# A change to a kernel

A Trainium2 kernel in raw Bass. Each change is traced through the code before it is run; then its result is given, and at the end why.

## The kernel

This version passes the check below.

~~~python
from contextlib import ExitStack
import concourse.bass as bass
from concourse import mybir
F32 = mybir.dt.float32
F32R = mybir.dt.float32r
ALU = mybir.AluOpType
ACT = mybir.ActivationFunctionType
AX_X = mybir.AxisListType.X
P = 128
GROUP = 8
WARM = (9, 3, 2, 9, 4, 4, 0, 6)
def adaln_ffn(nc, x, cond, W0, b0, W1, b1, W2, b2, weight, bias_k, W_base, b_base, A_w, B_w,
              router_w, cores, out):
    BATCH, CH, D = x.shape
    KC = W2.shape[1]
    O = W_base.shape[0]
    E, R, _ = cores.shape
    SPT = P // CH
    TILES = BATCH * CH // P
    GROUPS = TILES // GROUP
    DC = D // P
    OH = O // 2
    SM = R + E
    COLS = (OH + SM, OH)
    SCALING = 2.0
    AC = 8
    STACK = 3 * KC
    assert E * R == P and O % 2 == 0 and D % P == 0 and TILES % GROUP == 0 and BATCH == P
    HIGH, MIDDLE, LOW, BIAS = 0, 32, 64, 96
    YBUFS = 4
    NBIAS = 5
    x_t = x.rearrange("(g j s) c d -> g j (s c) d", j=GROUP, s=SPT)
    out_t = out.rearrange("(g j s) c d -> g j (s c) d", j=GROUP, s=SPT)
    with ExitStack() as ctx:
        def sb(name, shape, dt=F32):
            return ctx.enter_context(nc.sbuf_tensor(name, shape, dt))
        def ps(name, shape):
            return ctx.enter_context(nc.psum_tensor(name, shape, F32))
        def sem(name):
            return ctx.enter_context(nc.semaphore(name))
        ident = sb("ident", [P, P])
        ones_r = sb("ones_r", [P, P], F32R)
        gelu_one = sb("gelu_one", [P, 1])
        cond_sb = sb("cond_sb", [P, P])
        condT = sb("condT", [P, P])
        W0_sb = sb("W0_sb", [P, P])
        W1_sb = sb("W1_sb", [P, P])
        W2_sb = sb("W2_sb", [P, KC])
        b0_col = sb("b0_col", [P, 1])
        b1_col = sb("b1_col", [P, 1])
        b2_bc = sb("b2_bc", [P, KC])
        h1T = sb("h1T", [P, P])
        h2T = sb("h2T", [P, P])
        clog = sb("clog", [P, KC])
        cnmax = sb("cnmax", [P, 1])
        cexp = sb("cexp", [P, KC])
        csum = sb("csum", [P, 1])
        crinv = sb("crinv", [P, 1])
        att = sb("att", [P, KC])
        att_h = sb("att_h", [P, KC], F32R)
        att3 = sb("att3", [P, 3, KC])
        attS = sb("attS", [STACK, P], F32R)
        kw = sb("kw", [KC, CH + 1, CH])
        kw_h = sb("kw_h", [KC, CH + 1, CH], F32R)
        kw_l = sb("kw_l", [KC, CH + 1, CH], F32R)
        kwS = sb("kwS", [STACK, CH + 1, CH], F32R)
        ablk = sb("ablk", [P, TILES, SPT, CH])
        aggb_hl = sb("aggb_hl", [P, 2, CH], F32R)
        aggb_col = sb("aggb_col", [P, TILES])
        bias_rows = sb("bias_rows", [P, TILES * P])
        Wb_sb = sb("Wb_sb", [P, O // P, D])
        ar_sb = sb("ar_sb", [SM, D])
        Bw_sb = sb("Bw_sb", [P, O // P, R])
        bb_row = sb("bb_row", [1, O])
        cores_sb = sb("cores_sb", [P, R])
        WT_h = sb("WT_h", [P, DC, 2, COLS[0]], F32R)
        WT_l = sb("WT_l", [P, DC, 2, COLS[0]], F32R)
        wsum_s = sb("wsum_s", [P, SM])
        wsum_parts = sb("wsum_parts", [P, O // P, DC])
        scrap = sb("scrap", [P, O // P, P])
        scrap_ar = sb("scrap_ar", [SM, D])
        wsum_col = sb("wsum_col", [P, O // P])
        wsum_a = sb("wsum_a", [SM, 1])
        wsum_hl = sb("wsum_hl", [O // P, 2, P], F32R)
        bb_hl = sb("bb_hl", [1, 2, O], F32R)
        core_h = sb("core_h", [P, BIAS], F32R)
        core_l = sb("core_l", [P, BIAS], F32R)
        tail_w = sb("tail_w", [P, O], F32R)
        x_sb = sb("x_sb", [P, GROUP, D])
        yT_h = sb("yT_h", [P, YBUFS, DC, P], F32R)
        yT_l = sb("yT_l", [P, YBUFS, DC, P], F32R)
        small = sb("small", [P, SM])
        nmax = sb("nmax", [P, 1])
        eprob = sb("eprob", [P, E])
        esum = sb("esum", [P, 1])
        rinv = sb("rinv", [P, 1])
        z = sb("z", [P, E, R])
        zT_h = sb("zT_h", [P, P], F32R)
        zT_l = sb("zT_l", [P, P], F32R)
        tail_s = sb("tail_s", [P, 2, P], F32R)
        out_sb = sb("out_sb", [P, GROUP, O])
        pm = [ps("pm0", [P, 2, 512]), ps("pm1", [P, 2, 512])]
        pq = ps("pq", [P, 2, 512])
        px = ps("px", [P, 512])
        pz = ps("pz", [P, 512])
        agg_banks = [pq[:], pm[1][:], pm[0][:], pq[:]]
        w_banks = [pm[0][:, 0], pm[0][:, 1], pm[1][:, 0], pm[1][:, 1]]
        arT = pz[:, P:P + DC * SM]
        bwT = pm[1][0:R, 1]
        wsumT = pm[1][0:O // P, 0, 0:P]
        wsum_bc = pz[:, 0:SM]
        def pm_of(g, j):
            return pq if last_tile(g, j) else pm[j % 2]
        def pzT(g, j):
            return (px if last_tile(g, j) else pz)[:, 0:P]
        def pmT(g, j):
            return (px if last_tile(g, j) else pz)[0:BIAS, P:2 * P]
        def yT_bank(g, j):
            return pq[:, 1] if is_tile(g, j, 1) else px[:]
        ld_cond, ld_w0, ld_w1, ld_w2 = sem("ld_cond"), sem("ld_w0"), sem("ld_w1"), sem("ld_w2")
        ld_b0, ld_b1, ld_b2, ld_kw = sem("ld_b0"), sem("ld_b1"), sem("ld_b2"), sem("ld_kw")
        ld_ar, ld_bw, ld_bb = sem("ld_ar"), sem("ld_bw"), sem("ld_bb")
        ld_wb = [sem(f"ld_wb{k}") for k in range(DC)]
        ld_cores = sem("ld_cores")
        ld_x = [sem(f"ld_x{j}") for j in range(GROUP)]
        stored = [sem(f"stored{j}") for j in range(GROUP)]
        rows_back = sem("rows_back")
        tail_rows = sem("tail_rows")
        ones_set, zeros_set, ablk_zero_d, ablk_zero_p = (
            sem("ones_set"), sem("zeros_set"), sem("ablk_zero_d"), sem("ablk_zero_p"))
        ident_ok, tail_s_set = sem("ident_ok"), sem("tail_s_set")
        condT_ps, condT_ok = sem("condT_ps"), sem("condT_ok")
        h1_ps, h1_ok, h2_ps, h2_ok = sem("h1_ps"), sem("h1_ok"), sem("h2_ps"), sem("h2_ok")
        clog_ps, clog_ok, cnmax_ok, cexp_ok = sem("clog_ps"), sem("clog_ok"), sem("cnmax_ok"), sem("cexp_ok")
        crinv_ok, att_ok, att3_ok, attT_ps, attS_ok = (
            sem("crinv_ok"), sem("att_ok"), sem("att3_ok"), sem("attT_ps"), sem("attS_ok"))
        kw_h_ok, kw_l_ok, kwS_back = sem("kw_h_ok"), sem("kw_l_ok"), sem("kwS_back")
        aggw_ps, ablk_a, ablk_d = sem("aggw_ps"), sem("ablk_a"), sem("ablk_d")
        aggb_ps, aggb_hl_ok, aggb_col_ok = sem("aggb_ps"), sem("aggb_hl_ok"), sem("aggb_col_ok")
        arT_ps, arT_h_ok, arT_l_ok = sem("arT_ps"), sem("arT_h_ok"), sem("arT_l_ok")
        wT_ps, wT_h_ok, wT_l_ok = sem("wT_ps"), sem("wT_h_ok"), sem("wT_l_ok")
        wsum_parts_ok, wsum_last_ok, wsum_a_ok, wsum_col_ok, wsum_ps = (
            sem("wsum_parts_ok"), sem("wsum_last_ok"), sem("wsum_a_ok"), sem("wsum_col_ok"), sem("wsum_ps"))
        wsum_h_ok, wsum_l_ok, wsum_s_ok = sem("wsum_h_ok"), sem("wsum_l_ok"), sem("wsum_s_ok")
        bb_h_ok, bb_l_ok = sem("bb_h_ok"), sem("bb_l_ok")
        bwT_ps, bwT_h_ok, bwT_l_ok = sem("bwT_ps"), sem("bwT_h_ok"), sem("bwT_l_ok")
        core_h_ok, core_l_ok = sem("core_h_ok"), sem("core_l_ok")
        yT_ps, yT_h_ok, yT_l_ok = sem("yT_ps"), sem("yT_h_ok"), sem("yT_l_ok")
        u_ps = sem("u_ps")
        small_ok, nmax_ok, eprob_ok, rinv_ok, z_ok = (
            sem("small_ok"), sem("nmax_ok"), sem("eprob_ok"), sem("rinv_ok"), sem("z_ok"))
        zT_ps, zT_h_ok, zT_l_ok = sem("zT_ps"), sem("zT_h_ok"), sem("zT_l_ok")
        mT_ps, mT_h_ok, mT_l_ok = sem("mT_ps"), sem("mT_h_ok"), sem("mT_l_ok")
        brow_ok = sem("brow_ok")
        tail_ps = [sem("tail_ps0"), sem("tail_ps1")]
        final_ok = [sem("final_ok0"), sem("final_ok1")]
        block = ctx.enter_context(nc.Block())
        def tile_of(g, j):
            return g * GROUP + j
        def nth_of_parity(g, j):
            return g * (GROUP // 2) + j // 2
        def wait_past(eng, semaphore, n):
            if not (isinstance(n, int) and n <= 0):
                eng.wait_ge(semaphore, n)
        def back(g, j, n):
            return (g, j - n) if j >= n else (g - 1, j - n + GROUP)
        def ahead(g, j, n):
            return (g, j + n) if j + n < GROUP else (g + 1, j + n - GROUP)
        def real(g, j):
            return not isinstance(g, int) or 0 <= tile_of(g, j) < TILES
        def is_tile(g, j, t):
            return isinstance(g, int) and tile_of(g, j) == t
        def first(g, j):
            return is_tile(g, j, 0)
        def last_tile(g, j):
            return is_tile(g, j, TILES - 1)
        def run(eng, step, closing=None):
            for j in range(GROUP):
                step(0, j)
            with eng.Fori(1, GROUPS - 1) as g:
                for j in range(GROUP):
                    step(g, j)
            for j in range(GROUP - 2 if closing else GROUP):
                step(GROUPS - 1, j)
            if closing:
                closing(*((GROUPS - 1, GROUP - n) for n in (3, 2, 1)))
        @block.sync
        def _(sp):
            def load_wb(k):
                sp.dma_start(Wb_sb[:, :, k * P:(k + 1) * P],
                             W_base[:, k * P:(k + 1) * P].rearrange("(c p) d -> p c d", p=P)).then_inc(ld_wb[k], 16)
            def stack_kw(n, part):
                sp.dma_start(kwS[n * KC:(n + 1) * KC].bitcast(F32), part[:].bitcast(F32)).then_inc(kwS_back, 16)
            def load_x(g, j):
                sp.dma_start(x_sb[:, j, :], x_t[g, j]).then_inc(ld_x[j], 16)
            sp.dma_start(cond_sb[:], cond).then_inc(ld_cond, 16)
            sp.dma_start(W0_sb[:], W0).then_inc(ld_w0, 16)
            sp.dma_start(kw[:, 0:CH, :], weight.rearrange("k o i one -> k o (i one)")).then_inc(ld_kw, 16)
            sp.dma_start(kw[:, CH, :], bias_k).then_inc(ld_kw, 16)
            sp.dma_start(W1_sb[:], W1).then_inc(ld_w1, 16)
            load_wb(0)
            load_wb(1)
            sp.wait_ge(kw_h_ok, 1)
            stack_kw(0, kw_h)
            stack_kw(1, kw_h)
            sp.wait_ge(kw_l_ok, 1)
            stack_kw(2, kw_l)
            load_wb(2)
            load_wb(3)
            load_x(0, 0)
            load_x(0, 1)
            load_x(0, 2)
            load_x(0, 3)
            sp.wait_ge(zeros_set, 1)
            sp.wait_ge(bb_l_ok, 1)
            sp.dma_start(tail_w[BIAS + 3:BIAS + NBIAS, :].bitcast(F32),
                         bb_hl[:].rearrange("p r o -> p (r o)").bitcast(F32)).then_inc(tail_rows, 16)
            sp.wait_ge(aggb_hl_ok, 2)
            for r, part in enumerate((0, 1, 0)):
                sp.dma_start(bias_rows[BIAS + r:BIAS + r + 1, :],
                             aggb_hl[:, part, :].bitcast(F32)).then_inc(rows_back, 16)
            load_x(0, 4)
            sp.wait_ge(wsum_h_ok, 1)
            sp.wait_ge(wsum_l_ok, 1)
            for r, part in enumerate((0, 0, 1)):
                sp.dma_start(tail_w[BIAS + r:BIAS + r + 1, :].bitcast(F32),
                             wsum_hl[:, part, :].bitcast(F32)).then_inc(tail_rows, 16)
            for j in range(5, GROUP):
                load_x(0, j)
            def store(g, j):
                n = nth_of_parity(g, j)
                if last_tile(g, j):
                    for h in range(2):
                        cols = slice(h * OH, (h + 1) * OH)
                        sp.wait_ge(final_ok[j % 2], n + h + 1)
                        sp.dma_start(out_t[g, j][:, cols], out_sb[:, j, cols]).then_inc(stored[j], 16)
                else:
                    sp.wait_ge(final_ok[j % 2], n + 1)
                    sp.dma_start(out_t[g, j], out_sb[:, j, :]).then_inc(stored[j], 16)
            def step(g, j):
                if real(g, j):
                    store(g, j)
                    if real(g + 1, j):
                        sp.wait_ge(yT_ps, tile_of(g, j) + 1)
                        load_x(g + 1, j)
            run(sp, step)
            for j in range(GROUP):
                sp.wait_ge(stored[j], 16 * (GROUPS + (1 if j == GROUP - 1 else 0)))
        @block.gpsimd
        def _(pool):
            pool.memset(ident[:], 0.0).then_inc(ident_ok, 1)
            pool.wait_ge(ident_ok, 1)
            pool.affine_select(out=ident[:], in_=ident[:], compare_op=ALU.not_equal, fill=1.0, base=0,
                               pattern=[[-1, P]], channel_multiplier=1).then_inc(ident_ok, 1)
            pool.dma_start(b0_col[:], b0.unsqueeze(1)).then_inc(ld_b0, 16)
            pool.dma_start(b1_col[:], b1.unsqueeze(1)).then_inc(ld_b1, 16)
            pool.dma_start(W2_sb[:], W2).then_inc(ld_w2, 16)
            pool.dma_start(b2_bc[:], b2.unsqueeze(0).to_broadcast([P, KC])).then_inc(ld_b2, 16)
            pool.wait_ge(ident_ok, 2)
            pool.memset(ablk[:, TILES // 2:TILES], 0.0).then_inc(ablk_zero_p, 1)
            pool.dma_start(ar_sb[0:R, :], A_w).then_inc(ld_ar, 16)
            pool.dma_start(ar_sb[R:SM, :], router_w).then_inc(ld_ar, 16)
            pool.dma_start(Bw_sb[:], B_w.rearrange("(c p) r -> p c r", p=P)).then_inc(ld_bw, 16)
            pool.dma_start(bb_row[:], b_base.unsqueeze(0)).then_inc(ld_bb, 16)
            pool.dma_start(cores_sb[:], cores.rearrange("e r q -> (e r) q")).then_inc(ld_cores, 16)
            pool.wait_ge(ablk_zero_p, 1)
            pool.memset(core_h[:].bitcast(F32), 0.0)
            pool.memset(core_l[:].bitcast(F32), 0.0)
            pool.memset(tail_w[:].bitcast(F32), 0.0).then_inc(zeros_set, 1)
            pool.wait_ge(zeros_set, 1)
            pool.memset(tail_s[BIAS:P].bitcast(F32), 1.0).then_inc(tail_s_set, 1)
            pool.wait_ge(tail_s_set, 1)
            pool.wait_ge(ld_bb, 16)
            pool.tensor_copy(bb_hl[0:1, 0, :], bb_row[:]).then_inc(bb_h_ok, 1)
            pool.wait_ge(bb_h_ok, 1)
            pool.tensor_tensor(bb_hl[0:1, 1, :], bb_row[:], bb_hl[0:1, 0, :].bitcast(F32),
                               ALU.subtract).then_inc(bb_l_ok, 1)
            pool.wait_ge(bb_l_ok, 1)
            pool.wait_ge(rows_back, 16 * 3)
            def bias_rows_of(g, j):
                m = tile_of(g, j)
                par = j % 2
                wait_past(pool, brow_ok, m)
                wait_past(pool, tail_ps[par], 2 * nth_of_parity(g, j))
                pool.tensor_copy(tail_s[BIAS:BIAS + 3, par, :],
                                 bias_rows[BIAS:BIAS + 3, bass.ds(m * P, P)]).then_inc(brow_ok, 1)
            for j in range(GROUP):
                bias_rows_of(0, j)
            with pool.Fori(1, GROUPS) as g:
                for j in range(GROUP):
                    bias_rows_of(g, j)
        @block.tensor
        def _(pe):
            def mix(g, j):
                t = tile_of(g, j)
                pe.wait_ge(ld_x[j], 16 * (g + 1))
                if not is_tile(g, j, 1):
                    wait_past(pe, yT_l_ok, t)
                moving = ablk[:, bass.ds(t, 1), :, :].rearrange("p t s o -> p (t s o)")
                for k in range(DC):
                    last = pe.matmul(yT_bank(g, j)[:, k * P:(k + 1) * P], x_sb[:, j, k * P:(k + 1) * P], moving,
                                     start=True, stop=True)
                last.then_inc(yT_ps, 1)
            def product(g, j, half, k0=0, k1=DC):
                par = j % 2
                if half == 0 and not last_tile(g, j):
                    wait_past(pe, final_ok[par], nth_of_parity(g, j))
                for k in range(k0, k1):
                    if first(g, j) and half == 0:
                        pe.wait_ge(wT_l_ok, k + 1)
                    for n, (s, w) in enumerate(((yT_h, WT_h), (yT_h, WT_l), (yT_l, WT_h))):
                        last = pe.matmul(pm_of(g, j)[:, half, 0:COLS[half]], s[:, j % YBUFS, k, :],
                                         w[:, k, half, 0:COLS[half]],
                                         start=(k == 0 and n == 0), stop=(k == DC - 1 and n == 2))
                if half == 0:
                    last.then_inc(u_ps, 1)
            def z_transpose(g, j):
                m = tile_of(g, j)
                pe.wait_ge(z_ok, m + 1)
                pe.transpose(pzT(g, j), z[:].rearrange("p e r -> p (e r)"), ident[:]).then_inc(zT_ps, 1)
            def core_product(g, j):
                pe.wait_ge(zT_l_ok, tile_of(g, j) + 1)
                for n, (s, w) in enumerate(((core_h, zT_h), (core_h, zT_l), (core_l, zT_h))):
                    last = pe.matmul(pmT(g, j), s[:], w[:], start=(n == 0), stop=(n == 2))
                last.then_inc(mT_ps, 1)
            def tail(g, j):
                m = tile_of(g, j)
                par = j % 2
                pe.wait_ge(mT_l_ok, m + 1)
                for half in range(2):
                    pe.matmul(pm_of(g, j)[:, half, 0:OH], tail_s[:, par, :],
                              tail_w[:, half * OH:(half + 1) * OH],
                              start=False, stop=True, skip_group_check=True).then_inc(tail_ps[par], 1)
            def keep_busy(n, bank=pq[:, 0]):
                for _ in range(n):
                    pe.transpose(bank[:, 0:P], ident[:], ident[:])
            def transposes_w(k):
                pe.wait_ge(ld_wb[k], 16)
                for c in range(O // P):
                    last = pe.transpose(w_banks[k][:, c * P:(c + 1) * P],
                                        Wb_sb[:, c, k * P:(k + 1) * P], ident[:])
                last.then_inc(wT_ps, 1)
            pe.wait_ge(ident_ok, 2)
            keep_busy(WARM[0])
            pe.wait_ge(ld_cond, 16)
            pe.transpose(pz[:, 0:P], cond_sb[:], ident[:]).then_inc(condT_ps, 1)
            keep_busy(WARM[1])
            pe.wait_ge(ld_w0, 16)
            pe.wait_ge(condT_ok, 1)
            pe.matmul(pz[:, P:2 * P], W0_sb[:], condT[:], start=True, stop=True).then_inc(h1_ps, 1)
            keep_busy(WARM[2])
            pe.wait_ge(ld_w1, 16)
            pe.wait_ge(h1_ok, 1)
            pe.matmul(pz[:, 0:P], W1_sb[:], h1T[:], start=True, stop=True).then_inc(h2_ps, 1)
            keep_busy(WARM[7])
            pe.wait_ge(ld_w2, 16)
            pe.wait_ge(h2_ok, 1)
            pe.matmul(pz[:, P:P + KC], h2T[:], W2_sb[:], start=True, stop=True).then_inc(clog_ps, 1)
            transposes_w(0)
            keep_busy(WARM[3])
            pe.wait_ge(att3_ok, 2)
            pe.transpose(pz[0:STACK, 0:P], att3[:].rearrange("p n k -> p (n k)"), ident[:]).then_inc(attT_ps, 1)
            transposes_w(1)
            pe.wait_ge(kwS_back, 16 * 3)
            pe.wait_ge(attS_ok, 1)
            for n, banks in enumerate(agg_banks):
                if n == 2:
                    keep_busy(WARM[4], px)
                    pe.wait_ge(wT_l_ok, 2)
                if n == 3:
                    pe.matmul(pz[:, 2 * P:2 * P + CH], attS[:], kwS[:, CH, :], start=True, stop=True)
                    pe.matmul(pz[0:CH, 3 * P:4 * P], kwS[:, CH, :], attS[:], start=True, stop=True)
                    keep_busy(WARM[5], px)
                    pe.wait_ge(ablk_a, 1)
                for c in range(AC):
                    last = pe.matmul(banks[0:CH, c // 4, (c % 4) * P:(c % 4 + 1) * P], kwS[:, n * AC + c, :], attS[:],
                                     start=True, stop=True)
                last.then_inc(aggw_ps, 1)
            pe.wait_ge(ablk_d, 1)
            transposes_w(2)
            transposes_w(3)
            pe.wait_ge(ld_ar, 32)
            for k in range(DC):
                last = pe.transpose(arT[:, k * SM:(k + 1) * SM], ar_sb[:, k * P:(k + 1) * P], ident[0:SM, 0:SM])
            last.then_inc(arT_ps, 1)
            keep_busy(WARM[6], px)
            pe.wait_ge(ablk_a, 3)
            pe.wait_ge(ablk_d, 2)
            mix(0, 0)
            mix(0, 1)
            pe.wait_ge(wsum_a_ok, 1)
            pe.wait_ge(arT_l_ok, 1)
            pe.matmul(wsum_bc, wsum_a[:].to_broadcast([SM, P]), ident[0:SM, 0:SM],
                      start=True, stop=True).then_inc(aggb_ps, 1)
            def transposes_bw():
                pe.wait_ge(ld_bw, 16)
                for c in range(O // P):
                    last = pe.transpose(bwT[:, c * P:(c + 1) * P], Bw_sb[:, c, :], ident[:])
                last.then_inc(bwT_ps, 1)
            def column_sums():
                pe.wait_ge(wsum_col_ok, 1)
                pe.transpose(wsumT, wsum_col[:], ident[:]).then_inc(wsum_ps, 1)
            def step(g, j):
                r = back(g, j, 1)
                if first(*r):
                    pe.wait_ge(wsum_l_ok, 1)
                    pe.wait_ge(yT_l_ok, 2)
                if first(g, j):
                    pe.wait_ge(yT_l_ok, 1)
                product(g, j, 0)
                if first(g, j):
                    transposes_bw()
                if first(*r):
                    pe.wait_ge(core_l_ok, 1)
                if real(*r):
                    core_product(*r)
                mix(*ahead(g, j, 2))
                if first(g, j):
                    column_sums()
                if first(*r):
                    pe.wait_ge(tail_rows, 64)
                if first(*r):
                    pe.wait_ge(bwT_l_ok, 1)
                product(g, j, 1, 0, 1)
                if real(*r):
                    tail(*r)
                product(g, j, 1, 1, DC)
                if first(g, j):
                    pe.wait_ge(aggb_col_ok, SPT)
                z_transpose(g, j)
            def closing(y, a, b):
                product(*a, 0)
                core_product(*y)
                product(*b, 0)
                tail(*y)
                z_transpose(*a)
                product(*a, 1)
                core_product(*a)
                z_transpose(*b)
                product(*b, 1, 0, DC // 2)
                tail(*a)
                core_product(*b)
                product(*b, 1, DC // 2, DC)
                tail(*b)
            run(pe, step, closing)
        @block.scalar
        def _(act):
            def high_yT(g, j):
                act.wait_ge(yT_ps, tile_of(g, j) + 1)
                act.activation(yT_h[:, j % YBUFS].rearrange("p c t -> p (c t)"), yT_bank(g, j), ACT.Copy).then_inc(yT_h_ok, 1)
            def exps(g, j):
                act.wait_ge(nmax_ok, tile_of(g, j) + 1)
                act.activation(eprob[:], small[:, R:SM], ACT.Exp, bias=nmax[:, 0:1],
                               accum_out=esum[:, 0:1]).then_inc(eprob_ok, 1)
            def high_zT(g, j):
                act.wait_ge(zT_ps, tile_of(g, j) + 1)
                act.activation(zT_h[:], pzT(g, j), ACT.Copy).then_inc(zT_h_ok, 1)
            def high_mT(g, j):
                act.wait_ge(mT_ps, tile_of(g, j) + 1)
                wait_past(act, tail_ps[j % 2], 2 * nth_of_parity(g, j))
                act.activation(tail_s[0:BIAS, j % 2, :], pmT(g, j), ACT.Copy).then_inc(mT_h_ok, 1)
            def high_w(k):
                act.wait_ge(wT_ps, k + 1)
                act.activation(WT_h[:, k, :, 0:OH], w_banks[k].rearrange("p (h o) -> p h o", h=2),
                               ACT.Copy).then_inc(wT_h_ok, 1)
            def block_diagonal(n, b0=0, b1=2):
                act.wait_ge(aggw_ps, n + 1)
                c0, c1 = n * AC + b0 * AC // 2, n * AC + b1 * AC // 2
                from_ps = agg_banks[n][0:CH, b0:b1].rearrange("p b (c t s) -> p t (b c) s", c=AC // 2, s=SPT)
                for s in range(SPT):
                    last = act.activation(ablk[s * CH:(s + 1) * CH, :, s, c0:c1], from_ps[:, :, :, s],
                                          ACT.Copy)
                last.then_inc(ablk_a, 1)
            act.wait_ge(ones_set, 1)
            act.activation(gelu_one[:], ones_r[:, 0:1].bitcast(F32), ACT.Gelu)
            act.wait_ge(ld_b0, 16)
            act.wait_ge(h1_ps, 1)
            act.activation(h1T[:], pz[:, P:2 * P], ACT.Gelu, bias=b0_col[:, 0:1]).then_inc(h1_ok, 1)
            act.wait_ge(ld_b1, 16)
            act.wait_ge(h2_ps, 1)
            act.activation(h2T[:], pz[:, 0:P], ACT.Gelu, bias=b1_col[:, 0:1]).then_inc(h2_ok, 1)
            act.wait_ge(cnmax_ok, 1)
            act.activation(cexp[:], clog[:], ACT.Exp, bias=cnmax[:, 0:1], accum_out=csum[:, 0:1]).then_inc(cexp_ok, 1)
            high_w(0)
            act.wait_ge(attT_ps, 1)
            act.activation(attS[:], pz[0:STACK, 0:P], ACT.Copy).then_inc(attS_ok, 1)
            high_w(1)
            act.wait_ge(ablk_zero_d, 1)
            act.wait_ge(ablk_zero_p, 1)
            block_diagonal(0)
            block_diagonal(2)
            block_diagonal(3, 0, 1)
            high_w(2)
            high_w(3)
            act.wait_ge(arT_ps, 1)
            act.activation(WT_h[:, :, 0, OH:OH + SM], arT.rearrange("p (c s) -> p c s", c=DC),
                           ACT.Copy).then_inc(arT_h_ok, 1)
            act.activation(scrap_ar[:], ar_sb[:], ACT.Copy,
                           accum_out=wsum_a[:, 0:1]).then_inc(wsum_a_ok, 1)
            high_yT(0, 0)
            high_yT(0, 1)
            act.wait_ge(ld_wb[DC - 1], 16)
            for c in range(O // P):
                act.activation(scrap[:, c, :], Wb_sb[:, c, (DC - 1) * P:DC * P], ACT.Copy,
                               accum_out=wsum_parts[:, c, DC - 1:DC]).then_inc(wsum_last_ok, 1)
            def low_rank_weights():
                act.wait_ge(bwT_ps, 1)
                act.wait_ge(zeros_set, 1)
                for row in (HIGH, MIDDLE):
                    act.activation(tail_w[row:row + R, :], bwT, ACT.Copy,
                                   scale=SCALING).then_inc(bwT_h_ok, 1)
                act.wait_ge(ld_cores, 16)
                act.activation(core_h[:].rearrange("p (n c) -> p n c", n=3)[:, :, 0:R],
                               cores_sb[:].unsqueeze(1).to_broadcast([P, 3, R]), ACT.Copy).then_inc(core_h_ok, 1)
            def step(g, j):
                r = back(g, j, 1)
                if real(*r):
                    high_zT(*r)
                    high_mT(*r)
                exps(g, j)
                if first(g, j):
                    act.wait_ge(wsum_ps, 1)
                    act.activation(wsum_hl[:, 0, :], wsumT, ACT.Copy).then_inc(wsum_h_ok, 1)
                high_yT(*ahead(g, j, 2))
                if first(g, j):
                    low_rank_weights()
            def closing(y, a, b):
                high_zT(*y)
                high_mT(*y)
                exps(*a)
                high_zT(*a)
                exps(*b)
                high_mT(*a)
                high_zT(*b)
                high_mT(*b)
            run(act, step, closing)
        @block.vector
        def _(dve):
            def low(out_, whole, high):
                return dve.tensor_tensor(out_, whole, high.bitcast(F32), ALU.subtract)
            def low_yT(g, j):
                dve.wait_ge(yT_h_ok, tile_of(g, j) + 1)
                low(yT_l[:, j % YBUFS].rearrange("p c t -> p (c t)"), yT_bank(g, j),
                    yT_h[:, j % YBUFS].rearrange("p c t -> p (c t)")).then_inc(yT_l_ok, 1)
            def small_columns(g, j):
                m = tile_of(g, j)
                wait_past(dve, z_ok, m)
                dve.wait_ge(u_ps, m + 1)
                dve.scalar_tensor_tensor(out=small[:], in0=wsum_s[:], scalar=aggb_col[:, bass.ds(m, 1)],
                                         in1=pm_of(g, j)[:, 0, OH:OH + SM],
                                         op0=ALU.mult, op1=ALU.add).then_inc(small_ok, 1)
                dve.wait_ge(small_ok, m + 1)
                dve.tensor_reduce(nmax[:], small[:, R:SM], AX_X, ALU.max, negate=True).then_inc(nmax_ok, 1)
            def routed(g, j):
                m = tile_of(g, j)
                dve.wait_ge(eprob_ok, m + 1)
                dve.reciprocal(rinv[:], esum[:]).then_inc(rinv_ok, 1)
                wait_past(dve, zT_ps, m)
                dve.wait_ge(rinv_ok, m + 1)
                dve.scalar_tensor_tensor(out=z[:], in0=small[:, 0:R].unsqueeze(1).to_broadcast([P, E, R]),
                                         scalar=rinv[:, 0:1], in1=eprob[:].unsqueeze(2).to_broadcast([P, E, R]),
                                         op0=ALU.mult, op1=ALU.mult).then_inc(z_ok, 1)
            def low_zT(g, j):
                dve.wait_ge(zT_h_ok, tile_of(g, j) + 1)
                low(zT_l[:], pzT(g, j), zT_h[:]).then_inc(zT_l_ok, 1)
            def low_mT(g, j):
                dve.wait_ge(brow_ok, tile_of(g, j) + 1)
                dve.wait_ge(mT_h_ok, tile_of(g, j) + 1)
                low(tail_s[MIDDLE:MIDDLE + R, j % 2, :], pmT(g, j)[MIDDLE:MIDDLE + R, :],
                    tail_s[MIDDLE:MIDDLE + R, j % 2, :]).then_inc(mT_l_ok, 1)
            def final(g, j):
                par = j % 2
                n = nth_of_parity(g, j)
                wait_past(dve, stored[j], 16 * g)
                if last_tile(g, j):
                    for h in range(2):
                        cols = slice(h * OH, (h + 1) * OH)
                        dve.wait_ge(tail_ps[par], 2 * n + h + 1)
                        dve.tensor_tensor(out_sb[:, j, cols], pm_of(g, j)[:, h, 0:OH], x_sb[:, j, cols],
                                          ALU.add).then_inc(final_ok[par], 1)
                else:
                    dve.wait_ge(tail_ps[par], 2 * (n + 1))
                    dve.tensor_tensor(out_sb[:, j, :].rearrange("p (h o) -> p h o", h=2), pm_of(g, j)[:, :, 0:OH],
                                      x_sb[:, j, :].rearrange("p (h o) -> p h o", h=2),
                                      ALU.add).then_inc(final_ok[par], 1)
            def low_w(k):
                dve.wait_ge(wT_h_ok, k + 1)
                low(WT_l[:, k, :, 0:OH], w_banks[k].rearrange("p (h o) -> p h o", h=2),
                    WT_h[:, k, :, 0:OH]).then_inc(wT_l_ok, 1)
            def sum_w(k):
                dve.wait_ge(ld_wb[k], 16)
                dve.tensor_reduce(wsum_parts[:, :, k], Wb_sb[:, :, k * P:(k + 1) * P], AX_X,
                                  ALU.add).then_inc(wsum_parts_ok, 1)
            def block_diagonal(n, b0=0, b1=2):
                dve.wait_ge(aggw_ps, n + 1)
                c0, c1 = n * AC + b0 * AC // 2, n * AC + b1 * AC // 2
                from_ps = agg_banks[n][0:CH, b0:b1].rearrange("p b (c t s) -> p t (b c) s", c=AC // 2, s=SPT)
                for s in range(SPT):
                    last = dve.tensor_copy(ablk[s * CH:(s + 1) * CH, :, s, c0:c1], from_ps[:, :, :, s])
                last.then_inc(ablk_d, 1)
            dve.memset(ones_r[:].bitcast(F32), 1.0).then_inc(ones_set, 1)
            dve.memset(ablk[:, 0:TILES // 2], 0.0).then_inc(ablk_zero_d, 1)
            dve.wait_ge(condT_ps, 1)
            dve.tensor_copy(condT[:], pz[:, 0:P]).then_inc(condT_ok, 1)
            dve.wait_ge(ld_kw, 32)
            dve.tensor_copy(kw_h[:], kw[:]).then_inc(kw_h_ok, 1)
            dve.wait_ge(kw_h_ok, 1)
            low(kw_l[:], kw[:], kw_h[:]).then_inc(kw_l_ok, 1)
            sum_w(0)
            dve.wait_ge(ld_b2, 16)
            dve.wait_ge(clog_ps, 1)
            dve.tensor_tensor(clog[:], pz[:, P:P + KC], b2_bc[:], ALU.add).then_inc(clog_ok, 1)
            dve.wait_ge(clog_ok, 1)
            dve.tensor_reduce(cnmax[:], clog[:], AX_X, ALU.max, negate=True).then_inc(cnmax_ok, 1)
            dve.wait_ge(cexp_ok, 1)
            dve.reciprocal(crinv[:], csum[:]).then_inc(crinv_ok, 1)
            dve.wait_ge(crinv_ok, 1)
            dve.tensor_scalar(att_h[:], cexp[:], crinv[:, 0:1], None, ALU.mult).then_inc(att_ok, 1)
            dve.tensor_scalar(att[:], cexp[:], crinv[:, 0:1], None, ALU.mult).then_inc(att_ok, 1)
            dve.wait_ge(att_ok, 2)
            dve.tensor_copy(att3[:, 0::2, :], att_h[:].bitcast(F32).unsqueeze(1).to_broadcast([P, 2, KC])
                            ).then_inc(att3_ok, 1)
            low(att3[:, 1, :], att[:], att_h[:]).then_inc(att3_ok, 1)
            low_w(0)
            sum_w(1)
            low_w(1)
            dve.wait_ge(ablk_zero_d, 1)
            dve.wait_ge(ablk_zero_p, 1)
            block_diagonal(1)
            sum_w(2)
            block_diagonal(3, 1, 2)
            low_w(2)
            low_w(3)
            dve.wait_ge(arT_h_ok, 1)
            low(WT_l[:, :, 0, OH:OH + SM], arT.rearrange("p (c s) -> p c s", c=DC),
                WT_h[:, :, 0, OH:OH + SM]).then_inc(arT_l_ok, 1)
            low_yT(0, 0)
            dve.wait_ge(aggb_ps, 1)
            dve.tensor_copy(aggb_hl[:, 0, :], pz[:, 2 * P:2 * P + CH]).then_inc(aggb_hl_ok, 1)
            dve.wait_ge(aggb_hl_ok, 1)
            low(aggb_hl[:, 1, :], pz[:, 2 * P:2 * P + CH], aggb_hl[:, 0, :]).then_inc(aggb_hl_ok, 1)
            for s in range(SPT):
                dve.tensor_copy(aggb_col[s * CH:(s + 1) * CH, :],
                                pz[0:CH, 3 * P:4 * P].rearrange("p (t s) -> p s t", s=SPT)[:, s, :]
                                ).then_inc(aggb_col_ok, 1)
            dve.tensor_copy(wsum_s[:], wsum_bc).then_inc(wsum_s_ok, 1)
            low_yT(0, 1)
            dve.wait_ge(wsum_parts_ok, DC - 1)
            dve.wait_ge(wsum_last_ok, O // P)
            dve.tensor_reduce(wsum_col[:], wsum_parts[:], AX_X, ALU.add).then_inc(wsum_col_ok, 1)
            dve.wait_ge(wsum_s_ok, 1)
            dve.wait_ge(aggb_col_ok, SPT)
            def low_rank_weights():
                dve.wait_ge(bwT_h_ok, 2)
                dve.scalar_tensor_tensor(out=tail_w[LOW:LOW + R, :], in0=bwT, scalar=SCALING,
                                         in1=tail_w[HIGH:HIGH + R, :].bitcast(F32),
                                         op0=ALU.mult, op1=ALU.subtract).then_inc(bwT_l_ok, 1)
                dve.wait_ge(core_h_ok, 1)
                low(core_l[:, 0:R], cores_sb[:], core_h[:, 0:R])
                for row in (MIDDLE, LOW):
                    last = low(core_l[:, row:row + R], cores_sb[:], core_h[:, 0:R])
                last.then_inc(core_l_ok, 1)
            def step(g, j):
                r = back(g, j, 1)
                if real(*r):
                    low_zT(*r)
                small_columns(g, j)
                if real(*r):
                    low_mT(*r)
                if first(g, j):
                    dve.wait_ge(wsum_h_ok, 1)
                    low(wsum_hl[:, 1, :], wsumT, wsum_hl[:, 0, :]).then_inc(wsum_l_ok, 1)
                routed(g, j)
                if real(*r):
                    final(*r)
                low_yT(*ahead(g, j, 2))
                if first(g, j):
                    low_rank_weights()
            def closing(y, a, b):
                low_zT(*y)
                small_columns(*a)
                low_mT(*y)
                routed(*a)
                small_columns(*b)
                low_zT(*a)
                routed(*b)
                final(*y)
                low_mT(*a)
                low_zT(*b)
                final(*a)
                low_mT(*b)
                final(*b)
            run(dve, step, closing)
_INS = ['x', 'cond_128', 'L0_cond_W0', 'L0_cond_b0', 'L0_cond_W1', 'L0_cond_b1', 'L0_cond_W2', 'L0_cond_b2',
        'L0_cond_weight', 'L0_cond_bias_k', 'L0_ffn_W_base', 'L0_ffn_b_base', 'L0_ffn_A_w', 'L0_ffn_B_w',
        'L0_ffn_router_w', 'L0_ffn_cores']
def kernel(**inputs):
    import numpy as _np
    import concourse.bacc as _bacc
    from concourse import mybir as _mybir
    from concourse.bass_utils import run_bass_kernel_spmd as _run
    nc = _bacc.Bacc("TRN2", target_bir_lowering=False, num_devices=1)
    arrays, args = {}, []
    for name in _INS:
        a = _np.ascontiguousarray(inputs[name])
        arrays[f"in_{name}_dram"] = a
        args.append(nc.dram_tensor(f"in_{name}_dram", a.shape, _mybir.dt.from_np(a.dtype), kind="ExternalInput").ap())
    out = nc.dram_tensor("out_0_dram", inputs['x'].shape, _mybir.dt.float32, kind="ExternalOutput").ap()
    adaln_ffn(nc, *args, out)
    r = _run(nc, [arrays], core_ids=[0])
    return r.results[0]["out_0_dram"]
~~~

## The check

Each version is built for the chip and then run in the instruction-level simulator with its race detector on. The run must end, and the outputs must be finite and agree with the reference within bounds. A version can fail by a data race, a semaphore race, a deadlock, NaN or inf, wrong values, a read of memory that it has not written, or a refusal by the build. The simulator fills memory that was never written with NaN and refuses most reads of bytes that still belong to an earlier tile.

## Change 1, to the kernel above

~~~diff
--- before.py
+++ after.py
@@ -23,6 +23,7 @@
     SM = R + E
     COLS = (OH + SM, OH)
     SCALING = 2.0
+    KW, KB = KC * CH * CH // P, KC * CH // P
     AC = 8
     STACK = 3 * KC
     assert E * R == P and O % 2 == 0 and D % P == 0 and TILES % GROUP == 0 and BATCH == P
@@ -60,9 +61,12 @@
         att_h = sb("att_h", [P, KC], F32R)
         att3 = sb("att3", [P, 3, KC])
         attS = sb("attS", [STACK, P], F32R)
-        kw = sb("kw", [KC, CH + 1, CH])
-        kw_h = sb("kw_h", [KC, CH + 1, CH], F32R)
-        kw_l = sb("kw_l", [KC, CH + 1, CH], F32R)
+        kw = sb("kw", [P, KW])
+        kw_h = sb("kw_h", [P, KW], F32R)
+        kw_l = sb("kw_l", [P, KW], F32R)
+        kb = sb("kb", [P, KB])
+        kb_h = sb("kb_h", [P, KB], F32R)
+        kb_l = sb("kb_l", [P, KB], F32R)
         kwS = sb("kwS", [STACK, CH + 1, CH], F32R)
         ablk = sb("ablk", [P, TILES, SPT, CH])
         aggb_hl = sb("aggb_hl", [P, 2, CH], F32R)
@@ -118,7 +122,7 @@
         def yT_bank(g, j):
             return pq[:, 1] if is_tile(g, j, 1) else px[:]
         ld_cond, ld_w0, ld_w1, ld_w2 = sem("ld_cond"), sem("ld_w0"), sem("ld_w1"), sem("ld_w2")
-        ld_b0, ld_b1, ld_b2, ld_kw = sem("ld_b0"), sem("ld_b1"), sem("ld_b2"), sem("ld_kw")
+        ld_b0, ld_b1, ld_b2, ld_kw, ld_kb = sem("ld_b0"), sem("ld_b1"), sem("ld_b2"), sem("ld_kw"), sem("ld_kb")
         ld_ar, ld_bw, ld_bb = sem("ld_ar"), sem("ld_bw"), sem("ld_bb")
         ld_wb = [sem(f"ld_wb{k}") for k in range(DC)]
         ld_cores = sem("ld_cores")
@@ -135,6 +139,8 @@
         crinv_ok, att_ok, att3_ok, attT_ps, attS_ok = (
             sem("crinv_ok"), sem("att_ok"), sem("att3_ok"), sem("attT_ps"), sem("attS_ok"))
         kw_h_ok, kw_l_ok, kwS_back = sem("kw_h_ok"), sem("kw_l_ok"), sem("kwS_back")
+        kb_h_ok, kb_l_ok, kbS_back = sem("kb_h_ok"), sem("kb_l_ok"), sem("kbS_back")
+        y0_h_ok, y0_l_ok = sem("y0_h_ok"), sem("y0_l_ok")
         aggw_ps, ablk_a, ablk_d = sem("aggw_ps"), sem("ablk_a"), sem("ablk_d")
         aggb_ps, aggb_hl_ok, aggb_col_ok = sem("aggb_ps"), sem("aggb_hl_ok"), sem("aggb_col_ok")
         arT_ps, arT_h_ok, arT_l_ok = sem("arT_ps"), sem("arT_h_ok"), sem("arT_l_ok")
@@ -145,7 +151,8 @@
         bb_h_ok, bb_l_ok = sem("bb_h_ok"), sem("bb_l_ok")
         bwT_ps, bwT_h_ok, bwT_l_ok = sem("bwT_ps"), sem("bwT_h_ok"), sem("bwT_l_ok")
         core_h_ok, core_l_ok = sem("core_h_ok"), sem("core_l_ok")
-        yT_ps, yT_h_ok, yT_l_ok = sem("yT_ps"), sem("yT_h_ok"), sem("yT_l_ok")
+        yT_ps = sem("yT_ps")
+        yT_h_ok, yT_l_ok = sem("yT_h_ok"), sem("yT_l_ok")
         u_ps = sem("u_ps")
         small_ok, nmax_ok, eprob_ok, rinv_ok, z_ok = (
             sem("small_ok"), sem("nmax_ok"), sem("eprob_ok"), sem("rinv_ok"), sem("z_ok"))
@@ -190,25 +197,31 @@
                 sp.dma_start(Wb_sb[:, :, k * P:(k + 1) * P],
                              W_base[:, k * P:(k + 1) * P].rearrange("(c p) d -> p c d", p=P)).then_inc(ld_wb[k], 16)
             def stack_kw(n, part):
-                sp.dma_start(kwS[n * KC:(n + 1) * KC].bitcast(F32), part[:].bitcast(F32)).then_inc(kwS_back, 16)
+                sp.dma_start(kwS[n * KC:(n + 1) * KC, 0:CH, :].bitcast(F32), part[:].bitcast(F32)).then_inc(kwS_back, 16)
+            def stack_kb(n, part):
+                sp.dma_start(kwS[n * KC:(n + 1) * KC, CH, :].bitcast(F32), part[:].bitcast(F32)).then_inc(kbS_back, 16)
             def load_x(g, j):
                 sp.dma_start(x_sb[:, j, :], x_t[g, j]).then_inc(ld_x[j], 16)
             sp.dma_start(cond_sb[:], cond).then_inc(ld_cond, 16)
             sp.dma_start(W0_sb[:], W0).then_inc(ld_w0, 16)
-            sp.dma_start(kw[:, 0:CH, :], weight.rearrange("k o i one -> k o (i one)")).then_inc(ld_kw, 16)
-            sp.dma_start(kw[:, CH, :], bias_k).then_inc(ld_kw, 16)
+            sp.dma_start(kw[:], weight.rearrange("k (h o) i one -> (k h) (o i one)", h=P // KC)).then_inc(ld_kw, 16)
             sp.dma_start(W1_sb[:], W1).then_inc(ld_w1, 16)
             load_wb(0)
-            load_wb(1)
             sp.wait_ge(kw_h_ok, 1)
             stack_kw(0, kw_h)
             stack_kw(1, kw_h)
             sp.wait_ge(kw_l_ok, 1)
             stack_kw(2, kw_l)
+            load_wb(1)
             load_wb(2)
             load_wb(3)
             load_x(0, 0)
             load_x(0, 1)
+            sp.wait_ge(kb_h_ok, 1)
+            stack_kb(0, kb_h)
+            stack_kb(1, kb_h)
+            sp.wait_ge(kb_l_ok, 1)
+            stack_kb(2, kb_l)
             load_x(0, 2)
             load_x(0, 3)
             sp.wait_ge(zeros_set, 1)
@@ -256,6 +269,7 @@
             pool.dma_start(b1_col[:], b1.unsqueeze(1)).then_inc(ld_b1, 16)
             pool.dma_start(W2_sb[:], W2).then_inc(ld_w2, 16)
             pool.dma_start(b2_bc[:], b2.unsqueeze(0).to_broadcast([P, KC])).then_inc(ld_b2, 16)
+            pool.dma_start(kb[:], bias_k.rearrange("k (h o) -> (k h) o", h=P // KC)).then_inc(ld_kb, 16)
             pool.wait_ge(ident_ok, 2)
             pool.memset(ablk[:, TILES // 2:TILES], 0.0).then_inc(ablk_zero_p, 1)
             pool.dma_start(ar_sb[0:R, :], A_w).then_inc(ld_ar, 16)
@@ -295,7 +309,7 @@
                 t = tile_of(g, j)
                 pe.wait_ge(ld_x[j], 16 * (g + 1))
                 if not is_tile(g, j, 1):
-                    wait_past(pe, yT_l_ok, t)
+                    wait_past(pe, yT_l_ok, t - 1)
                 moving = ablk[:, bass.ds(t, 1), :, :].rearrange("p t s o -> p (t s o)")
                 for k in range(DC):
                     last = pe.matmul(yT_bank(g, j)[:, k * P:(k + 1) * P], x_sb[:, j, k * P:(k + 1) * P], moving,
@@ -307,6 +321,7 @@
                     wait_past(pe, final_ok[par], nth_of_parity(g, j))
                 for k in range(k0, k1):
                     if first(g, j) and half == 0:
+                        pe.wait_ge(y0_l_ok, k // (DC // 2) + 1)
                         pe.wait_ge(wT_l_ok, k + 1)
                     for n, (s, w) in enumerate(((yT_h, WT_h), (yT_h, WT_l), (yT_l, WT_h))):
                         last = pe.matmul(pm_of(g, j)[:, half, 0:COLS[half]], s[:, j % YBUFS, k, :],
@@ -368,8 +383,6 @@
                     keep_busy(WARM[4], px)
                     pe.wait_ge(wT_l_ok, 2)
                 if n == 3:
-                    pe.matmul(pz[:, 2 * P:2 * P + CH], attS[:], kwS[:, CH, :], start=True, stop=True)
-                    pe.matmul(pz[0:CH, 3 * P:4 * P], kwS[:, CH, :], attS[:], start=True, stop=True)
                     keep_busy(WARM[5], px)
                     pe.wait_ge(ablk_a, 1)
                 for c in range(AC):
@@ -388,8 +401,11 @@
             pe.wait_ge(ablk_d, 2)
             mix(0, 0)
             mix(0, 1)
+            pe.wait_ge(arT_l_ok, 1)
+            pe.wait_ge(kbS_back, 16 * 3)
+            pe.matmul(pz[:, 2 * P:2 * P + CH], attS[:], kwS[:, CH, :], start=True, stop=True)
+            pe.matmul(pz[0:CH, 3 * P:4 * P], kwS[:, CH, :], attS[:], start=True, stop=True)
             pe.wait_ge(wsum_a_ok, 1)
-            pe.wait_ge(arT_l_ok, 1)
             pe.matmul(wsum_bc, wsum_a[:].to_broadcast([SM, P]), ident[0:SM, 0:SM],
                       start=True, stop=True).then_inc(aggb_ps, 1)
             def transposes_bw():
@@ -404,8 +420,6 @@
                 r = back(g, j, 1)
                 if first(*r):
                     pe.wait_ge(wsum_l_ok, 1)
-                    pe.wait_ge(yT_l_ok, 2)
-                if first(g, j):
                     pe.wait_ge(yT_l_ok, 1)
                 product(g, j, 0)
                 if first(g, j):
@@ -495,9 +509,12 @@
             act.wait_ge(arT_ps, 1)
             act.activation(WT_h[:, :, 0, OH:OH + SM], arT.rearrange("p (c s) -> p c s", c=DC),
                            ACT.Copy).then_inc(arT_h_ok, 1)
+            act.wait_ge(yT_ps, 1)
+            for c in (0, DC // 2):
+                act.activation(yT_h[:, 0, c:c + DC // 2].rearrange("p c t -> p (c t)"),
+                               px[:, c * P:(c + DC // 2) * P], ACT.Copy).then_inc(y0_h_ok, 1)
             act.activation(scrap_ar[:], ar_sb[:], ACT.Copy,
                            accum_out=wsum_a[:, 0:1]).then_inc(wsum_a_ok, 1)
-            high_yT(0, 0)
             high_yT(0, 1)
             act.wait_ge(ld_wb[DC - 1], 16)
             for c in range(O // P):
@@ -539,7 +556,7 @@
             def low(out_, whole, high):
                 return dve.tensor_tensor(out_, whole, high.bitcast(F32), ALU.subtract)
             def low_yT(g, j):
-                dve.wait_ge(yT_h_ok, tile_of(g, j) + 1)
+                dve.wait_ge(yT_h_ok, tile_of(g, j))
                 low(yT_l[:, j % YBUFS].rearrange("p c t -> p (c t)"), yT_bank(g, j),
                     yT_h[:, j % YBUFS].rearrange("p c t -> p (c t)")).then_inc(yT_l_ok, 1)
             def small_columns(g, j):
@@ -602,7 +619,7 @@
             dve.memset(ablk[:, 0:TILES // 2], 0.0).then_inc(ablk_zero_d, 1)
             dve.wait_ge(condT_ps, 1)
             dve.tensor_copy(condT[:], pz[:, 0:P]).then_inc(condT_ok, 1)
-            dve.wait_ge(ld_kw, 32)
+            dve.wait_ge(ld_kw, 16)
             dve.tensor_copy(kw_h[:], kw[:]).then_inc(kw_h_ok, 1)
             dve.wait_ge(kw_h_ok, 1)
             low(kw_l[:], kw[:], kw_h[:]).then_inc(kw_l_ok, 1)
@@ -622,6 +639,10 @@
                             ).then_inc(att3_ok, 1)
             low(att3[:, 1, :], att[:], att_h[:]).then_inc(att3_ok, 1)
             low_w(0)
+            dve.wait_ge(ld_kb, 16)
+            dve.tensor_copy(kb_h[:], kb[:]).then_inc(kb_h_ok, 1)
+            dve.wait_ge(kb_h_ok, 1)
+            low(kb_l[:], kb[:], kb_h[:]).then_inc(kb_l_ok, 1)
             sum_w(1)
             low_w(1)
             dve.wait_ge(ablk_zero_d, 1)
@@ -634,7 +655,10 @@
             dve.wait_ge(arT_h_ok, 1)
             low(WT_l[:, :, 0, OH:OH + SM], arT.rearrange("p (c s) -> p c s", c=DC),
                 WT_h[:, :, 0, OH:OH + SM]).then_inc(arT_l_ok, 1)
-            low_yT(0, 0)
+            for n, c in enumerate((0, DC // 2)):
+                dve.wait_ge(y0_h_ok, n + 1)
+                low(yT_l[:, 0, c:c + DC // 2].rearrange("p c t -> p (c t)"), px[:, c * P:(c + DC // 2) * P],
+                    yT_h[:, 0, c:c + DC // 2].rearrange("p c t -> p (c t)")).then_inc(y0_l_ok, 1)
             dve.wait_ge(aggb_ps, 1)
             dve.tensor_copy(aggb_hl[:, 0, :], pz[:, 2 * P:2 * P + CH]).then_inc(aggb_hl_ok, 1)
             dve.wait_ge(aggb_hl_ok, 1)
~~~

### Trace

1. Hunks in order.
 - Constants `KW`, `KB`. `CH` = 32 follows from four `agg_banks` of `AC` = 8. `DC` = 4 follows from four `w_banks`. So `TILES` = 32, `SPT` = 4 and `GROUPS` = 4. `KC` is not printed; 8 is used as the example, giving KW = 64 and KB = 2.
 - `kw*` become `[P, KW]`, with new `kb*` of `[P, KB]`.
 - New semaphores: `ld_kb`, `kb_h_ok`, `kb_l_ok`, `kbS_back`, `y0_h_ok`, `y0_l_ok`.
 - Sync: `stack_kw` writes rows 0:CH of `kwS`, `stack_kb` writes row CH. One `ld_kw` load, and `load_wb(1)` comes later.
 - Pool: `kb` load.
 - PE: `mix` waits for `t - 1`, `product` gains `y0_l_ok`, the two bias matmuls move behind `mix(0, 1)`, and the `yT_l_ok` waits change.
 - ACT and DVE: tile 0's high and low parts are split into two halves of `px`. DVE gains the `kb` split.

2. Layout of the stacked weights. The load "k (h o) i one -> (k h) (o i one)" puts kernel k in partitions 16k..16k+15, 64 values each. The destination is `[8, 32, 32]`, 1024 values per partition in order, so flat orders agree. Do unequal shapes pass the builder? The passing `bias_rows` DMA sends `[128, 32]` into `[1, 4096]`, and equal element counts suffice there. No later dim steps a partition on either side. For the bias, `[128, 2]` goes into `[8, 32]`, again in order.

3. Semaphore totals. `ld_kw` gets one 16 and the wait is 16. `kwS_back` gets three DMAs and the wait is 48, and `kbS_back` likewise. The full total means all three have landed. About 105 semaphores existed and six are added, below the 256 on the core, of which some are reserved. SBUF shrinks: three buffers of 4224 B become 256 B each plus 8 B each.

4. Does any row of `kwS` reach a matmul unwritten? The aggregates read `kwS[:, n * AC + c, :]`, rows 0..31, after `kwS_back` 48. Row 32 is read only by the two moved matmuls after `kbS_back` 48. Both are covered.

5. Could the sync queue block for ever on `kb_h_ok`? DVE reaches it after `low_w(0)`, which needs `wT_h_ok` 1, hence `ld_wb[0]`, issued earlier. The attention chain before it needs `W0`, `W1` and Pool loads, all issued. `ld_kb` comes from Pool before any blocking wait on sync. `load_wb(1)` stands behind `kw_l_ok`, which DVE raises before `sum_w(0)`. No cycle.

6. Moved bias matmuls and `pz`. `arT` occupies columns 128 up to 128 + 4·SM. The old order kept bias results at 256 alive while `arT` was written, so SM ≤ 32. Now PE waits `arT_l_ok` before writing `pz`, after ACT's and DVE's reads. DVE reads the results after `aggb_ps` on the later `wsum_bc` matmul; matmuls complete in program order. `attS` has no later writer. DVE raises `arT_l_ok` before it needs `y0_h_ok` or `aggb_ps`, and ACT's `wsum_a_ok` needs only `yT_ps` 1 from `mix(0, 0)`. This wait chain ends.

7. Renumbered counts. Tile 0 no longer raises `yT_h_ok` or `yT_l_ok`, so tile m leaves them at m.
 - `low_yT(0, 1)` waits `yT_h_ok` 1, tile 1.
 - `mix(0, 0)` has n = -1, skipped. `mix(0, 2)` waits 1, and PE passed `y0_l_ok` 2 in `product(0, 0, 0)`, so `px` is free.
 - `mix(0, 3)` waits 2, tile 2, which also covers `product(0, 2, 0)`.
 - Middle: tile 16 waits 15, tile 15 done.
 - Last: tile 31 waits 30. `product(*b, 0)` follows `core_product(*y)`, whose `zT_l_ok` 30 comes from DVE after `low_yT` of tile 31.
 - Step (0, 1) waits `yT_l_ok` 1, which is tile 1. Correct.
 - `product` of tile 0: k = 0, 1 wait `y0_l_ok` 1 and k = 2, 3 wait 2, matching the halves.

8. Operands of the added DVE work. `kb_h` is a copy to F32R, and `kb_l` waits `kb_h_ok` and reads two SBUF inputs from partition 0. The halved `low` has one PSUM input and one SBUF input. All are legal.

9. Split tile 0 and bank `px`. ACT issues activation A0 on `px[:, 0:256]`, raising `y0_h_ok` to 1, then A1 on `px[:, 256:512]`. DVE waits `y0_h_ok` ≥ 1 and runs L0 on `px[:, 0:256]`. Is anything between L0 and A1? L0 waits only for A0, and A1 waits only for `yT_ps` 1. Nothing orders them. `px` is `[P, 512]` fp32, 2 KiB, exactly one bank, and both operands span all four quadrants. The Trainium skill's PSUM page states that ScalarE-read against VectorE-read on one bank and quadrant raises the collision error, disjoint columns included, and returns wrong data.

10. Does the timing really bring them together? DVE finishes `WT_l` for `arT` right after `arT_h_ok`, and ACT's A0 comes after that same increment. DVE has little else before `wait_ge(y0_h_ok, 1)`. When A0 ends, A1 starts at once and reads 256 columns, over 200 ns; L0 starts after the semaphore delay. Overlap is the expected case.

11. Does the kernel already hold such a pair? `block_diagonal(3, 0, 1)` on ACT uses `pq[:, 0]` and DVE's `(3, 1, 2)` uses `pq[:, 1]`, separate banks. `low_w(0)` and `high_w(1)` are in `pm[0][:, 0]` and `pm[0][:, 1]`. `low_zT` and `low_mT` each wait for the whole ACT read of `pz`. So the old code never exercises unordered reads of one bank, and its pass does not show that the detector tolerates them.

12. Weighing. Values, counts, layout and wait chains hold. The single fault is the unordered pair A1 and L0 on bank `px`. No byte is written in that pair, so a detector watching only overlapping writes would let it through, but one that follows the bank rule reports it. The forecast is a PSUM bank conflict, with real doubt over whether read against read is checked.

Verdict before the run: it fails with a data race (chance of passing: 46 in 100).

### Result

The version failed with a data race.

~~~text
PsumBankConflict: PSUM bank conflict (core 0): DVE READ(px) and the earlier Activation READ(px) both use PSUM bank 6, partitions 0-31, and nothing orders them: the earlier instruction is Activation instruction #24 and engine DVE is only synchronized with Activation instructions through #23.
Prior Instruction I-1704 : ACT Activation out=[dt.float32r@yT_h_set+256:[[2048, 128], [1, 256]]] in=[dt.float32@px_set+256:[[512, 128], [1, 256]], 0, 1, 0] func=ActivationFunctionType.Copy  update:S[y0_h_ok]++1
Current Instruction I-2048 : DVE TensorTensor wait:S[y0_h_ok]>=1 out=[dt.float32r@yT_l_set:[[2048, 128], [1, 256]]] in=[dt.float32@px_set:[[512, 128], [1, 256]], dt.float32@yT_h_set:[[2048, 128], [1, 256]]] op=AluOpType.subtract  update:S[y0_l_ok]++1
~~~

## Trying a fix

Step 9 found this fault. Activation #24 (I-1704) is its A1, reading `px` at +256; I-2048 is L0 on DVE, synchronized only through #23, A0. The repair tried here orders DVE's first `px` read behind both halves: one wait for `y0_h_ok` 2.

~~~diff
--- before.py
+++ after.py
@@ -656,6 +656,6 @@
             low(WT_l[:, :, 0, OH:OH + SM], arT.rearrange("p (c s) -> p c s", c=DC),
                 WT_h[:, :, 0, OH:OH + SM]).then_inc(arT_l_ok, 1)
-            for n, c in enumerate((0, DC // 2)):
-                dve.wait_ge(y0_h_ok, n + 1)
+            dve.wait_ge(y0_h_ok, 2)
+            for c in (0, DC // 2):
                 low(yT_l[:, 0, c:c + DC // 2].rearrange("p c t -> p (c t)"), px[:, c * P:(c + DC // 2) * P],
                     yT_h[:, 0, c:c + DC // 2].rearrange("p c t -> p (c t)")).then_inc(y0_l_ok, 1)
~~~

ACT raises `y0_h_ok` twice without needing `y0_l_ok`, so the wait for 2 ends and leaves no ACT read of `px` beside DVE's. DVE still raises `y0_l_ok` per half, so `product` keeps its staged waits, and the 2 it needs before `mix(0, 2)` still covers both engines' reads. No space or total changes. A second fault hidden behind the first, in the renumbered `yT_l_ok` waits, is the remaining risk; the counts recomputed agree. Chance of passing: 90 in 100.

The patched version passed the check.

The run confirms that the single wait orders both ACT Copies before DVE's subtractions, and that the renumbered `yT_l_ok` waits pass with it; the patched version was not run on a chip. The patch cures the fault and keeps `product`'s staged waits, but gives up the overlap of L0 with A1. Another place is ACT: a wait for `y0_l_ok` 1 before the second Copy would also order the pair.

## Why change 1 failed

The deciding rule, from the Trainium skill's PSUM page, is that two engines may not use one bank and quadrant at once, read against read and disjoint columns included. Before the change `high_yT(0, 0)` was one Copy over the whole bank, and `low_yT(0, 0)` waited for it. On a chip, reads that overlap raise PSUM_COLLISION and mostly return wrong data, by that page; this kernel's chip timing is not run.

The trace in hindsight. The forecast was right, by the true cause, though its chance of 46 left the result nearly open. Step 9 decided it. Recounted: 105 semaphores before and 6 added, 4224 B per old `kw` buffer, tile 31 waiting for 30. The result settles the doubt of step 12: the checker does report read against read on disjoint columns. The overlap expected in step 10 stays unproven, since the message shows only a missing order. The patched version passed with the renumbered counts of step 7 in place. `KC` = 8 in steps 1 to 3 was an example, not a printed value, and nothing in the finding rests on it.

To carry over. When one engine's evacuation of a PSUM bank is split so that another engine can start after the first part, check that the first engine's remaining accesses to that bank and quadrant are ordered against the other engine's accesses there, reads and writes alike; disjoint columns and read-only access do not help.
